# A change to a kernel

A Trainium2 kernel in Tile for eight cores. Each change is traced through the code before it is run; then its result is given, and at the end why.

## The inputs

From the reference program:

~~~python
kernel_name = 'mk_seq_postln_d1_jaxref_r8_02c4b4'
_drawn_inputs = setup_float32
def setup_float32(seed: int=0):
    np.random.seed(seed)
    _w = jnp.asarray
    def _L0_attn_setup():
        import jax, jax.numpy as jnp
        import numpy as np
        DIM = 128
        HEADS = 16
        DIM_HEAD = DIM // HEADS
        LATENT = DIM // 4
        SCALE = DIM_HEAD ** (-0.5)
        key = jax.random.key(0)
        ks = jax.random.split(key, 8)
        B, S = (2, 256)
        init = lambda k, shape, fan_in: jax.random.normal(k, shape, jnp.float32) * fan_in ** (-0.5)
        return {'x': jax.random.normal(ks[0], (B, S, DIM), jnp.float32), 'Wq': init(ks[1], (DIM, DIM), DIM), 'bq': jnp.zeros((DIM,), jnp.float32), 'Wl': init(ks[2], (DIM, LATENT), DIM), 'bl': jnp.zeros((LATENT,), jnp.float32), 'Wk': init(ks[3], (LATENT, DIM), LATENT), 'bk': jnp.zeros((DIM,), jnp.float32), 'Wv': init(ks[4], (LATENT, DIM), LATENT), 'bv': jnp.zeros((DIM,), jnp.float32), 'Wo': init(ks[5], (DIM, DIM), DIM), 'bo': jnp.zeros((DIM,), jnp.float32)}
    _L0_attn_in = _L0_attn_setup()
    def _L0_ffn_setup():
        import jax, jax.numpy as jnp
        import numpy as np
        B, L, H, E, FF, C = (4, 256, 128, 8, 512, 2)
        key = jax.random.key(0)
        ks = jax.random.split(key, 6)
        s = 0.02
        return {'x': jax.random.normal(ks[0], (B, L, H), dtype=jnp.float32), 'Wg': jax.random.normal(ks[1], (H, E), dtype=jnp.float32) * s, 'W1': jax.random.normal(ks[2], (E, H, FF), dtype=jnp.float32) * s, 'b1': jnp.zeros((E, FF), dtype=jnp.float32), 'W2': jax.random.normal(ks[3], (E, FF, H), dtype=jnp.float32) * s, 'b2': jnp.zeros((E, H), dtype=jnp.float32)}
    _L0_ffn_in = _L0_ffn_setup()
    _d = {'L0_attn_x': _L0_attn_in['x'], 'L0_attn_Wq': _L0_attn_in['Wq'], 'L0_attn_bq': _L0_attn_in['bq'], 'L0_attn_Wl': _L0_attn_in['Wl'], 'L0_attn_bl': _L0_attn_in['bl'], 'L0_attn_Wk': _L0_attn_in['Wk'], 'L0_attn_bk': _L0_attn_in['bk'], 'L0_attn_Wv': _L0_attn_in['Wv'], 'L0_attn_bv': _L0_attn_in['bv'], 'L0_attn_Wo': _L0_attn_in['Wo'], 'L0_attn_bo': _L0_attn_in['bo'], 'L0_ffn_Wg': _L0_ffn_in['Wg'], 'L0_ffn_W1': _L0_ffn_in['W1'], 'L0_ffn_b1': _L0_ffn_in['b1'], 'L0_ffn_W2': _L0_ffn_in['W2'], 'L0_ffn_b2': _L0_ffn_in['b2']}
    _x0 = _d['L0_attn_x']
    _d['L0_attn_x'] = jax.random.normal(jax.random.fold_in(jax.random.key(0), 1), (16, 256, 128), dtype=_x0.dtype)
    del _x0
    return _d
def setup_float32(seed=0):
    import zlib
    import numpy as np
    out = dict(_drawn_inputs(seed))
    spreads = {'L0_attn_bq': (0.0, 0.436),
     'L0_attn_bl': (0.0, 0.1),
     'L0_attn_bk': (0.0, 0.8),
     'L0_attn_bv': (0.0, 0.1),
     'L0_attn_bo': (0.0, 0.1),
     'L0_ffn_b1': (0.0, 0.427),
     'L0_ffn_b2': (0.0, 0.1)}
    factors = {}
    for name, (base, spread) in spreads.items():
        noise = np.random.default_rng([zlib.crc32(name.encode()), seed]).standard_normal(out[name].shape)
        drawn = base * np.exp(spread * noise) if base else spread * noise
        out[name] = jnp.asarray(drawn.astype(out[name].dtype))
    for name, factor in factors.items():
        out[name] = (out[name] * factor).astype(out[name].dtype)
    return out
def setup_inputs():
    return {k: jnp.asarray(v).astype(jnp.bfloat16) for k, v in setup_float32(0).items()}
~~~

## The kernel

This version passes the check below.

~~~python
import numpy as np
import ml_dtypes
import concourse.bass as bass
from concourse import mybir
from concourse.libnrt import CoreAddress, get_dma_mask_from_physical, logical_to_physical_core_id
BF16 = mybir.dt.bfloat16
FP16 = mybir.dt.float16
F32 = mybir.dt.float32
ALU = mybir.AluOpType
ACTF = mybir.ActivationFunctionType
AX = mybir.AxisListType
ET = mybir.EngineType
DIM = 128
NH = 16
DH = 8
LAT = 32
E = 8
FF = 512
K_SEL = 1024
EPS = 1e-5
SCALE = DH ** -0.5
NCAND = 16
NITER = 6
GROUPS = [list(range(8))]
def input_shard_spec():
    return {"L0_attn_x": (("core_a", "core_b", "hbm"), None, None)}
def _consts():
    p = np.arange(128)
    ident = np.eye(128, dtype=np.float32)
    cbf = ident.astype(ml_dtypes.bfloat16)
    cols = []
    for v in range(4):
        cols.append(((p % 32) // 8 == v).astype(np.float32))
    c = p % NCAND
    offs = [2.0 * (c + 1) / 17.0 ** (i + 1) for i in range(NITER)] + [np.zeros(128)]
    cols.append(offs[0] - 1.0)
    for i in range(NITER):
        cols.append(offs[i + 1] - offs[i])
    for i in range(NITER):
        cols += [np.full(128, 2.0 / 17.0 ** (i + 1))] * NCAND
    cf = np.stack(cols, axis=1).astype(np.float32)
    cf = np.concatenate([cf, ident], axis=1).astype(np.float32)
    c16 = (p[:, None] % NCAND == np.arange(NCAND)[None, :]).astype(np.float16)
    return cbf, np.ascontiguousarray(cf), c16
def kernel(tc, ins, outs):
    nc = tc.nc
    out = outs[0]
    x_d = ins["L0_attn_x"]
    cbf_np, cf_np, c16_np = _consts()
    cbf_d = nc.inline_tensor(cbf_np, name="k_cbf")
    cf_d = nc.inline_tensor(cf_np, name="k_cf")
    c16_d = nc.inline_tensor(c16_np, name="k_c16")
    NCF = cf_np.shape[1]
    with tc.sbuf_pool(name="w", bufs=1) as wp, tc.sbuf_pool(name="work", bufs=4) as kp, \
            tc.psum_pool(name="small", bufs=1) as smp, tc.manual_schedule(engines={ET.PE, ET.Activation, ET.DVE, ET.Pool, ET.SP}):
        a2a_in = wp.tile([128, 512], F32, name="a2a_in")
        a2a_out = wp.tile([128, 512], F32, name="a2a_out")
        tau_all = wp.tile([1, 8, 1], F32, name="tau_all")
        o_mine = [wp.tile([128, 2, 128], BF16, name=f"o_mine{b}") for b in range(2)]
        o_all = [wp.tile([128, 8, 256], BF16, name=f"o_all{b}") for b in range(2)]
        with tc.collective(replica_groups=GROUPS, shared_outs=[a2a_out[:], tau_all[:], o_all[0][:], o_all[1][:]],
                           sems=4) as cc:
            s_a2a, s_tau, *s_out = cc.sems
            x_sb = wp.tile([128, 4, 128], BF16, name="x_sb")
            cbf = wp.tile([128, 128], BF16, name="cbf")
            ident = cbf[:, 0:128]
            wl = wp.tile([128, 128], BF16, name="wl")
            wq = wp.tile([128, 128], BF16, name="wq")
            wk = wp.tile([128, 128], BF16, name="wk")
            wv = wp.tile([128, 128], BF16, name="wv")
            bl = wp.tile([128, 1], BF16, name="bl")
            bq = wp.tile([128, 1], BF16, name="bq")
            bo = wp.tile([128, 128], BF16, name="bo")
            wo = wp.tile([128, 128], BF16, name="wo")
            cf = wp.tile([128, NCF], F32, name="cf")
            m16 = wp.tile([128, NCAND], FP16, name="m16")
            wg = wp.tile([128, E], BF16, name="wg")
            wg0 = wp.tile([128, E], BF16, name="wg0")
            w1 = wp.tile([128, E, FF], BF16, name="w1")
            w10 = wp.tile([128, E, FF], BF16, name="w10")
            w2 = wp.tile([128, E, 4, 128], BF16, name="w2")
            b2z = wp.tile([128, 4, 128], BF16, name="b2z")
            dum = wp.tile([1, 8], F32, name="dum")
            onesb = wp.tile([128, 128], BF16, name="onesb")
            km = wp.tile([128, 2, 4, 256], BF16, name="km")
            nc.vector.memset(onesb[:], 1.0)
            nc.vector.memset(dum[:], 0.0)
            nc.vector.memset(wk[:], 0.0)
            nc.vector.memset(wv[:], 0.0)
            nc.vector.memset(wl[:, LAT:128], 0.0)
            nc.vector.memset(bl[:], 0.0)
            nc.vector.memset(bl[LAT:LAT + 1, :], 1.0)
            nc.vector.memset(km[:, 0], 0.0)
            def xload(eng, b):
                eng.dma_start(out=x_sb[:, 2 * b:2 * b + 2, :], in_=x_d[b].rearrange("(p i) d -> p i d", i=2))
            xload(nc.sync, 0)
            nc.scalar.dma_start(out=cbf[:], in_=cbf_d[:, :])
            nc.sync.dma_start(out=wl[:, 0:LAT], in_=ins["L0_attn_Wl"][:, :])
            nc.scalar.dma_start(out=wq[:], in_=ins["L0_attn_Wq"][:, :])
            nc.sync.dma_start(out=wk[0:LAT, :], in_=ins["L0_attn_Wk"][:, :])
            nc.scalar.dma_start(out=wk[LAT:LAT + 1, :], in_=ins["L0_attn_bk"][:].unsqueeze(0))
            nc.sync.dma_start(out=cf[:], in_=cf_d[:, :])
            xload(nc.sync, 1)
            nc.gpsimd.dma_start(out=bl[0:LAT, :], in_=ins["L0_attn_bl"][:].unsqueeze(1))
            nc.gpsimd.dma_start(out=bq[:], in_=ins["L0_attn_bq"][:].unsqueeze(1))
            nc.gpsimd.dma_start(out=wv[0:LAT, :], in_=ins["L0_attn_Wv"][:, :])
            nc.gpsimd.dma_start(out=wv[LAT:LAT + 1, :], in_=ins["L0_attn_bv"][:].unsqueeze(0))
            vmask = cf[:, 0:4]
            C0 = 4
            C1 = C0 + 1 + NITER
            C2 = C1 + NITER * NCAND
            identf = cf[:, C2:C2 + 128]
            nc.scalar.activation(dum[:], dum[:], ACTF.Exp)
            gbh = wp.tile([128, 128], BF16, name="gbh")
            gb = wp.tile([128, 4, E], F32, name="gb")
            ones_f = wp.tile([1, 128], F32, name="ones_f")
            mhalf = wp.tile([128, 4], F32, name="mhalf")
            half = wp.tile([128, 1], F32, name="half")
            latT = wp.tile([128, 512], BF16, name="latT")
            vaug = wp.tile([128, 4, NH, DH + 1], BF16, name="vaug")
            ht = wp.tile([128, 4, 128], BF16, name="ht")
            nc.vector.memset(vaug[:, :, :, DH:DH + 1], 1.0)
            nc.vector.memset(ht[:, :, 0:1], 1.0)
            nc.vector.memset(bo[:], 0.0)
            nc.vector.memset(gbh[:], 0.0)
            nc.gpsimd.memset(mhalf[:], -0.5)
            nc.gpsimd.memset(half[:], 0.5)
            nc.gpsimd.memset(km[:, 1], 0.0)
            nc.gpsimd.memset(ones_f[:], 1.0)
            nc.gpsimd.memset(b2z[:], 0.0)
            nc.gpsimd.memset(w10[0:1, :, :], 0.0)
            nc.sync.dma_start(out=wo[:], in_=ins["L0_attn_Wo"][:, :])
            nc.sync.dma_start(out=bo[0:1, :], in_=ins["L0_attn_bo"][:].unsqueeze(0))
            nc.sync.dma_start(out=m16[:], in_=c16_d[:, :])
            nc.sync.dma_start(out=wg[:], in_=ins["L0_ffn_Wg"][:, :])
            nc.sync.dma_start(out=wg0[:], in_=ins["L0_ffn_Wg"][0:1, :].broadcast_to([128, E]))
            W1 = ins["L0_ffn_W1"]
            nc.sync.dma_start(out=w1[0:1, :, :], in_=ins["L0_ffn_b1"][:, :].unsqueeze(0))
            for g in range(2):
                es = slice(4 * g, 4 * g + 4)
                nc.sync.dma_start(out=w1[1:128, es, :], in_=W1[es, 1:128, :].rearrange("e h f -> h e f"))
                nc.sync.dma_start(out=w10[1:128, es, :],
                                  in_=W1[es, 0:1, :].rearrange("e h f -> h e f").broadcast_to([127, 4, FF]))
            for g in range(2):
                es = slice(4 * g, 4 * g + 4)
                nc.sync.dma_start(out=w2[:, es], in_=ins["L0_ffn_W2"][es].rearrange("e (c p) h -> p e c h", p=128))
            for t in range(4):
                nc.sync.dma_start(out=b2z[8 * t:8 * t + 8, t, :], in_=ins["L0_ffn_b2"][:, :])
            xT = wp.tile([128, 512], BF16, name="xT")
            qT = wp.tile([128, 512], BF16, name="qT")
            qm = wp.tile([128, 2, 4, 256], BF16, name="qm")
            h_sb = wp.tile([128, 4, 128], BF16, name="h_sb")
            hT = wp.tile([128, 4, 128], BF16, name="hT")
            def tok(b):
                return slice(b * 256, (b + 1) * 256)
            def warm(n, tag):
                w_ps = smp.tile([128, 128], F32, name="w_ps", tag=tag)
                for _ in range(n):
                    nc.tensor.matmul(w_ps[:], lhsT=onesb[:], rhs=onesb[:], start=True, stop=True)
            def proj_x(b, tag):
                t_ps = smp.tile([128, 256], BF16, name="t_ps", tag=tag)
                for i in range(2):
                    nc.tensor.transpose(t_ps[:, i * 128:(i + 1) * 128], x_sb[:, 2 * b + i, :], ident)
                nc.vector.tensor_copy(xT[:, tok(b)], t_ps[:])
            def proj_lat(b, tag):
                lat_ps = smp.tile([128, 256], F32, name="lat_ps", tag=tag)
                nc.tensor.matmul(lat_ps[:], lhsT=wl[:], rhs=xT[:, tok(b)], start=True, stop=True)
                nc.vector.tensor_scalar(latT[:, tok(b)], lat_ps[:], bl[:], None, op0=ALU.add)
            def proj_q(b, dst, eng):
                nc.tensor.matmul(dst, lhsT=wq[:], rhs=xT[:, tok(b)], start=True, stop=True)
                if eng is nc.scalar:
                    nc.scalar.activation(qT[:, tok(b)], dst, ACTF.Identity, bias=bq[:])
                else:
                    nc.vector.tensor_scalar(qT[:, tok(b)], dst, bq[:], None, op0=ALU.add)
            def proj_k(b, dst):
                nc.tensor.matmul(dst, lhsT=wk[:], rhs=latT[:, tok(b)], start=True, stop=True)
            def rows_k(b, src, r, eng):
                rows = slice(32 * r, 32 * r + 32)
                if eng is nc.scalar:
                    nc.scalar.copy(km[rows, b, r, :], src[rows, :])
                else:
                    nc.vector.tensor_copy(km[rows, b, r, :], src[rows, :])
            def mask_q(b, v):
                nc.vector.tensor_scalar(qm[:, b, v, :], qT[:, tok(b)], vmask[:, v:v + 1], None, op0=ALU.mult)
            def proj_v(b, tag):
                v_ps = smp.tile([128, 2, 128], F32, name="v_ps", tag=tag)
                for i in range(2):
                    t = 2 * b + i
                    nc.tensor.matmul(v_ps[:, i, :], lhsT=latT[:, t * 128:(t + 1) * 128], rhs=wv[:],
                                     start=True, stop=True)
                nc.vector.tensor_copy(vaug[:, 2 * b:2 * b + 2, :, 0:DH],
                                      v_ps[:].rearrange("p t (h d) -> p t h d", h=NH))
            UNITS = [(b, jb, rp, vp) for b in range(2) for jb in range(2) for vp in range(2) for rp in range(2)]
            s_tiles, p_tiles, pvs = {}, {}, {}
            def scores(g):
                b, jb, rp, vp = UNITS[g]
                s_ps = bigp.tile([128, 2, 2, 256], F32, name="s_ps", tag="bg")
                s_tiles[g] = s_ps
                for ri in range(2):
                    nc.tensor.matmul(s_ps[:, ri], lhsT=km[:, b, 2 * rp + ri, jb * 128:(jb + 1) * 128],
                                     rhs=qm[:, b, 2 * vp:2 * vp + 2, :], start=True, stop=True)
            def expo(g):
                pt = kp.tile([128, 2, 2, 256], BF16, name="pt")
                p_tiles[g] = pt
                nc.scalar.activation(pt[:], s_tiles.pop(g)[:], ACTF.Exp, scale=SCALE)
            def pvmul(g):
                b, jb, rp, vp = UNITS[g]
                blk = 2 * b + jb
                first = g % 8 == 0
                if first:
                    pvs[b] = smp.tile([128, 2, NH, DH + 1], F32, name="pv", tag="B" if b == 0 else "A")
                pv, pt = pvs[b], p_tiles.pop(g)
                for ri in range(2):
                    for vi in range(2):
                        h = 4 * (2 * rp + ri) + 2 * vp + vi
                        for ib in range(2):
                            nc.tensor.matmul(pv[:, ib, h, :], lhsT=pt[:, ri, vi, ib * 128:(ib + 1) * 128],
                                             rhs=vaug[:, blk, h, :], start=first, stop=(jb == 1),
                                             skip_group_check=True)
                            first = False
            ats, ys, mvs, rss = {}, {}, {}, {}
            def att_norm(b):
                pv = pvs.pop(b)
                rec = kp.tile([128, 2, NH], F32, name="rec")
                nc.vector.reciprocal(rec[:], pv[:, :, :, DH])
                at = kp.tile([128, 2, 128], BF16, name="at")
                nc.vector.tensor_tensor(at[:].rearrange("p i (h d) -> p i h d", h=NH), pv[:, :, :, 0:DH],
                                        rec[:].unsqueeze(3).broadcast_to([128, 2, NH, DH]), op=ALU.mult)
                ats[b] = at
            def att_res(b, tag):
                y_ps = smp.tile([128, 2, 128], F32, name="y_ps", tag=tag)
                ys[b] = y_ps
                for i in range(2):
                    nc.tensor.matmul(y_ps[:, i, :], lhsT=ident, rhs=x_sb[:, 2 * b + i, :], start=(i == 0), stop=False,
                                     skip_group_check=True)
                    nc.tensor.matmul(y_ps[:, i, :], lhsT=onesb[:], rhs=bo[:], start=False, stop=False,
                                     skip_group_check=True)
            def att_T(b, tag):
                aT_ps = smp.tile([128, 2, 128], BF16, name="aT_ps", tag=tag)
                for i in range(2):
                    nc.tensor.transpose(aT_ps[:, i, :], ats[b][:, i, :], ident)
                aT = kp.tile([128, 2, 128], BF16, name="aT")
                nc.vector.tensor_copy(aT[:], aT_ps[:])
                ats[b] = aT
            def att_out(b):
                aT = ats.pop(b)
                for i in range(2):
                    nc.tensor.matmul(ys[b][:, i, :], lhsT=aT[:, i, :], rhs=wo[:], start=False, stop=True,
                                     skip_group_check=True)
            def ln_stats(src, key):
                st = kp.tile([128, 2, 6], F32, name="st")
                mv = kp.tile([128, 2, 2], F32, name="mv")
                for i in range(2):
                    nc.vector.bn_stats(st[:, i, :], src[:, i, :])
                for i in range(2):
                    nc.vector.bn_aggr(mv[:, i, :], st[:, i, :])
                ve = kp.tile([128, 2], F32, name="ve")
                nc.vector.tensor_scalar(ve[:], mv[:, :, 1], EPS, None, op0=ALU.add)
                rs = kp.tile([128, 2], F32, name="rs")
                nc.gpsimd.tensor_tensor(rs[:], ve[:], mhalf[:, 0:2], op=ALU.pow)
                mvs[key], rss[key] = mv, rs
            def att_ht(b):
                for i in range(2):
                    nc.vector.tensor_scalar(ht[:, 2 * b + i, 1:128], ys[b][:, i, 1:128], mvs[b][:, i, 0:1],
                                            rss[b][:, i:i + 1], op0=ALU.subtract, op1=ALU.mult)
            def att_h(b):
                for i in range(2):
                    nc.vector.tensor_scalar(h_sb[:, 2 * b + i, :], ys[b][:, i, :], mvs[b][:, i, 0:1],
                                            rss[b][:, i:i + 1], op0=ALU.subtract, op1=ALU.mult)
            def ht_T(b, tag):
                hT_ps = smp.tile([128, 2, 128], BF16, name="hT_ps", tag=tag)
                for i in range(2):
                    nc.tensor.transpose(hT_ps[:, i, :], ht[:, 2 * b + i, :], ident)
                nc.vector.tensor_copy(hT[:, 2 * b:2 * b + 2, :], hT_ps[:])
            hTf = hT[:].rearrange("p t k -> p (t k)")
            def logits(b, tag):
                l_ps = smp.tile([128, 256], F32, name="l_ps", tag=tag)
                nc.tensor.matmul(l_ps[:], lhsT=wgr[:].rearrange("p e c -> p (e c)"), rhs=hTf[:, tok(b)],
                                 start=True, stop=True)
                nc.vector.tensor_copy(a2a_in[:, tok(b)], l_ps[:])
            lt = wp.tile([128, 4, E], F32, name="lt")
            def logits_T(b, tag):
                lt_ps = smp.tile([128, 2, E], F32, name="lt_ps", tag=tag)
                for i in range(2):
                    t = 2 * b + i
                    nc.tensor.matmul(lt_ps[:, i, :], lhsT=a2a_in[:, t * 128:(t + 1) * 128],
                                     rhs=identf.rearrange("p (e c) -> p e c", c=NCAND)[:, :, 0],
                                     start=True, stop=True)
                nc.vector.tensor_copy(lt[:, 2 * b:2 * b + 2, :], lt_ps[:])
            wgp = wp.tile([128, E], BF16, name="wgp")
            wgr = wp.tile([128, E, NCAND], BF16, name="wgr")
            w1p = wp.tile([128, E, FF], BF16, name="w1p")
            sq = wp.tile([128, E], BF16, name="sq")
            bnd2 = wp.tile([128, 1], F32, name="bnd2")
            bnd = wp.tile([128, 1], F32, name="bnd")
            off = wp.tile([128, 1 + NITER], F32, name="off")
            stp = wp.tile([128, NITER, NCAND + 1], F32, name="stp")
            def prep_gate(tag):
                nc.vector.tensor_sub(wgp[:], wg[:], wg0[:])
                nc.vector.tensor_copy(wgr[:], wgp[:].unsqueeze(2).broadcast_to([128, E, NCAND]))
                nc.vector.tensor_mul(sq[:], wg[:], wg[:])
                nrm_ps = smp.tile([128, E], F32, name="nrm_ps", tag=tag)
                nc.tensor.matmul(nrm_ps[:], lhsT=onesb[:], rhs=sq[:], start=True, stop=True)
                nc.vector.tensor_reduce(bnd2[:], nrm_ps[:], axis=AX.X, op=ALU.max)
                nc.vector.tensor_scalar(bnd2[:], bnd2[:], 128.0 * 1.05, 1e-12, op0=ALU.mult, op1=ALU.add)
                nc.gpsimd.tensor_tensor(bnd[:], bnd2[:], half[:], op=ALU.pow)
            def prep_steps():
                nc.vector.tensor_scalar(off[:], cf[:, C0:C1], bnd[:], None, op0=ALU.mult)
                nc.vector.tensor_scalar(stp[:, :, 0:NCAND], cf[:, C1:C2].rearrange("p (i c) -> p i c", c=NCAND),
                                        bnd[:], None, op0=ALU.mult)
            def prep_w1(e):
                nc.vector.tensor_sub(w1p[:, e, :], w1[:, e, :], w10[:, e, :])
            FU = [(b, e) for b in range(2) for e in range(E)]
            u_tiles, h_tiles, y2s = {}, {}, {}
            ysb = wp.tile([128, E, 4, 128], BF16, name="ysb")
            def ffn1(f, half_):
                b, e = FU[f]
                if half_ == 0:
                    u_tiles[f] = fp.tile([128, 4, 256], F32, name="u_ps", tag="u")
                for c in (2 * half_, 2 * half_ + 1):
                    nc.tensor.matmul(u_tiles[f][:, c, :], lhsT=w1p[:, e, c * 128:(c + 1) * 128], rhs=hTf[:, tok(b)],
                                     start=True, stop=True)
            def gelu(f):
                hid = kp.tile([128, 4, 256], BF16, name="hid")
                h_tiles[f] = hid
                nc.scalar.activation(hid[:], u_tiles.pop(f)[:], ACTF.Gelu)
            def ffn2(f, i):
                b, e = FU[f]
                if i == 0:
                    y2s[f] = fp.tile([128, 2, 128], F32, name="y2", tag="y2")
                hid = h_tiles[f]
                for c in range(4):
                    nc.tensor.matmul(y2s[f][:, i, :], lhsT=hid[:, c, i * 128:(i + 1) * 128], rhs=w2[:, e, c, :],
                                     start=(c == 0), stop=(c == 3))
            def ffn_ev(f):
                b, e = FU[f]
                y2 = y2s.pop(f)
                if f in GATED:
                    for i in range(2):
                        nc.vector.tensor_scalar(ysb[:, e, 2 * b + i, :], y2[:, i, :], gb[:, 2 * b + i, e:e + 1], None,
                                                op0=ALU.mult)
                elif f % 4 == 3:
                    nc.scalar.copy(ysb[:, e, 2 * b:2 * b + 2, :], y2[:])
                else:
                    nc.vector.tensor_copy(ysb[:, e, 2 * b:2 * b + 2, :], y2[:])
            cmp = wp.tile([128, 512], FP16, name="cmp")
            srch = {}
            def search_init():
                n_ps = smp.tile([128, NCAND + 1], F32, name="n_ps", tag="B")
                nc.vector.memset(n_ps[:, NCAND:NCAND + 1], 1e9)
                srch["n"] = n_ps
                srch["cand"] = off[:, 0:1]
            def search_count(it):
                cnt = kp.tile([128, 1], FP16, name="cnt")
                with nc.allow_low_precision(reason="counts up to 512 are exact in fp16"):
                    nc.vector.tensor_scalar(cmp[:], a2a_out[:], srch["cand"], 0.0, op0=ALU.is_ge, op1=ALU.add,
                                            accum_out=cnt[:])
                srch["cnt"] = cnt
                nc.vector.tensor_add(stp[:, it, NCAND:NCAND + 1], srch["cand"], off[:, it + 1:it + 2])
            def search_sum(it):
                nc.tensor.matmul(srch["n"][:, 0:NCAND], lhsT=srch["cnt"][:].broadcast_to([128, 128]), rhs=m16[:],
                                 start=True, stop=True)
            def search_update(it):
                ge = kp.tile([128, NCAND + 1], F32, name="ge")
                cand = kp.tile([128, 1], F32, name="cand")
                nc.vector.scalar_tensor_tensor(ge[:], srch["n"][:], float(K_SEL) - 0.5, stp[:, it, :],
                                               op0=ALU.is_ge, op1=ALU.mult, accum_out=cand[:])
                srch["cand"] = cand[:]
            def search_send():
                inc = cc.remote_dma_broadcast_einops(tau_all[:], srch["cand"][0:1, :], remote_sem=s_tau,
                                                     repeat="R p f -> S p R f")
                cc.wait_inc(s_tau, inc, acquire=[tau_all[:]])
            sg = wp.tile([128, 4, E], F32, name="sg")
            gT = wp.tile([128, 128], BF16, name="gT")
            zs = {}
            def gate_sig():
                nc.scalar.activation(sg[:], lt[:], ACTF.Tanh, scale=0.5)
                nc.vector.tensor_scalar(sg[:], sg[:], 0.5, 0.5, op0=ALU.mult, op1=ALU.add)
            def gates():
                tb_ps = smp.tile([128, E], F32, name="tb_ps", tag="A")
                nc.tensor.matmul(tb_ps[:], lhsT=ones_f[:], rhs=tau_all[:].rearrange("p r f -> p (r f)"),
                                 start=True, stop=True)
                gm = wp.tile([128, 4, E], F32, name="gm")
                nc.vector.tensor_tensor(gm[:], lt[:], tb_ps[:].unsqueeze(1).broadcast_to([128, 4, E]), op=ALU.is_ge)
                nc.vector.tensor_tensor(gb[:], gm[:], sg[:], op=ALU.mult)
                nc.gpsimd.tensor_copy(gbh[:, 0:32].rearrange("p (t e) -> p t e", e=E), gb[:])
            def gates_T():
                gT_ps = smp.tile([128, 128], BF16, name="gT_ps", tag="A")
                nc.tensor.transpose(gT_ps[:], gbh[:], ident)
                nc.vector.tensor_copy(gT[:], gT_ps[:])
            dgs = {}
            def diag(t, e, eng):
                dg = dgp.tile([128, 128], BF16, name="dg", tag=f"dg{t}_{e}")
                dgs[t, e] = dg
                if eng == "v":
                    nc.vector.tensor_scalar(dg[:], ident, gb[:, t, e:e + 1], None, op0=ALU.mult)
                elif eng == "p":
                    nc.gpsimd.tensor_scalar(dg[:], ident, gb[:, t, e:e + 1], 1.0, op0=ALU.mult, op1=ALU.mult)
                else:
                    nc.scalar.activation(dg[:], ident, ACTF.Copy, scale=gb[:, t, e:e + 1])
            def comb_start(b, tag):
                z_ps = smp.tile([128, 2, 128], F32, name="z_ps", tag=tag)
                zs[b] = z_ps
                for i in range(2):
                    t = 2 * b + i
                    nc.tensor.matmul(z_ps[:, i, :], lhsT=ident, rhs=h_sb[:, t, :], start=(i == 0), stop=False,
                                     skip_group_check=True)
                    nc.tensor.matmul(z_ps[:, i, :], lhsT=gT[:], rhs=b2z[:, t, :], start=False, stop=False,
                                     skip_group_check=True)
            def comb(b, i, e, last):
                t = 2 * b + i
                lhsT = ident if 8 * b + e in GATED else dgs[t, e][:]
                nc.tensor.matmul(zs[b][:, i, :], lhsT=lhsT, rhs=ysb[:, e, t, :], start=False, stop=last,
                                 skip_group_check=True)
            def final(b):
                z = zs[b]
                for i in range(2):
                    nc.vector.tensor_scalar(o_mine[b][:, i, :], z[:, i, :], mvs[2 + b][:, i, 0:1],
                                            rss[2 + b][:, i:i + 1], op0=ALU.subtract, op1=ALU.mult)
            def phys(arm, r):
                return logical_to_physical_core_id(arm.logical - arm.logical % 8 + r, arm.node_id_4)
            def deliver():
                ov = out[:, :, :].rearrange("(r b) (p i) d -> b p r (i d)", r=8, b=2, i=2)
                for arm in tc.SwitchCoreId([ET.Pool, ET.SP, ET.Activation], n=512):
                    me = arm.logical % 8
                    if me == 0:
                        for b in range(2):
                            nc.scalar.dma_start(out=ov[b][:, 0], in_=o_mine[b][:].rearrange("p t h -> p (t h)"))
                        for b in range(2):
                            inc = sum(get_dma_mask_from_physical(phys(arm, r), phys(arm, 0)).bit_count()
                                      for r in range(1, 8))
                            cc.wait_inc(s_out[b], inc, acquire=[o_all[b][:]])
                            nc.sync.dma_start(out=ov[b][:, 1:5], in_=o_all[b][:, 1:5])
                            nc.scalar.dma_start(out=ov[b][:, 5:8], in_=o_all[b][:, 5:8])
                    else:
                        to = CoreAddress.from_physical(phys(arm, 0))
                        for b in range(2):
                            cc.remote_dma(o_all[b][:, me, :], o_mine[b][:].rearrange("p t h -> p (t h)"),
                                          remote_sem=s_out[b], pid=to.pnc, routing_id=to.rid,
                                          dma_engine_mask=get_dma_mask_from_physical(phys(arm, me), phys(arm, 0)))
            with tc.psum_pool(name="big", bufs=3) as bigp:
                warm(21, "B")
                proj_x(0, "A")
                q0 = bigp.tile([128, 256], F32, name="q0", tag="bg")
                k0 = bigp.tile([128, 256], F32, name="k0", tag="bg")
                warm(4, "B")
                proj_lat(0, "A")
                proj_q(0, q0[:], nc.scalar)
                warm(4, "B")
                proj_k(0, k0[:])
                mask_q(0, 0)
                mask_q(0, 1)
                rows_k(0, k0, 0, nc.vector)
                rows_k(0, k0, 1, nc.scalar)
                warm(9, "B")
                scores(0)
                rows_k(0, k0, 2, nc.vector)
                rows_k(0, k0, 3, nc.vector)
                proj_v(0, "A")
                scores(1)
                mask_q(0, 2)
                mask_q(0, 3)
                def side(g):
                    if g == 0:
                        proj_x(1, "A")
                    elif g == 1:
                        proj_lat(1, "A")
                    elif g == 2:
                        q1 = smp.tile([128, 256], F32, name="q1", tag="A")
                        proj_q(1, q1[:], nc.vector)
                        for v in range(4):
                            mask_q(1, v)
                    elif g == 3:
                        proj_v(1, "A")
                    elif g == 4:
                        k1 = smp.tile([128, 256], F32, name="k1", tag="A")
                        proj_k(1, k1[:])
                        for r in range(4):
                            rows_k(1, k1, r, nc.vector)
                    elif g == 6:
                        prep_gate("A")
                        prep_steps()
                    elif g == 7:
                        att_norm(0)
                    elif g == 8:
                        att_T(0, "B")
                    elif g == 9:
                        att_res(0, "B")
                        att_out(0)
                        ln_stats(ys[0], 0)
                        prep_w1(0)
                        prep_w1(1)
                        att_ht(0)
                        att_h(0)
                        prep_w1(2)
                    elif g == 13:
                        ht_T(0, "B")
                    elif g == 14:
                        logits(0, "B")
                        prep_w1(3)
                        prep_w1(4)
                def keep_warm(n):
                    w_ps = bigp.tile([128, 128], F32, name="w_ps", tag="bg")
                    for _ in range(n):
                        nc.tensor.matmul(w_ps[:], lhsT=onesb[:], rhs=onesb[:], start=True, stop=True)
                for g in range(16):
                    expo(g)
                    if g + 2 < 16:
                        scores(g + 2)
                    pvmul(g)
                    side(g)
                    if g == 14:
                        keep_warm(8)
            with tc.psum_pool(name="ffn", bufs=2, reuse_waits="tile") as fp, tc.sbuf_pool(name="dgp", bufs=1) as dgp:
                nc.scalar.activation(dum[:], dum[:], ACTF.Gelu)
                GATED = {14, 15}
                ev = []
                def at(t, fn, *a):
                    ev.append((t, len(ev), fn, a))
                T0, TF = 2.3, 1.06
                at(0, att_res, 1, "B")
                at(0, att_norm, 1)
                at(0.1, ffn1, 0, 0)
                at(0.35, ffn1, 0, 1)
                at(1.2, att_T, 1, "A")
                at(1.3, ffn1, 1, 0)
                at(1.65, att_out, 1)
                at(1.85, ffn1, 1, 1)
                at(2.0, ln_stats, ys, 1)
                at(3.5, att_ht, 1)
                at(4.25, ht_T, 1, "A")
                at(4.75, att_h, 1)
                at(4.7, logits, 1, "A")
                def send_logits():
                    inc = cc.remote_dma_broadcast_einops(a2a_out[:], a2a_in[:], remote_sem=s_a2a,
                                                         rearrange="R (S c) f -> S (R c) f")
                    cc.wait_inc(s_a2a, inc, acquire=[a2a_out[:]])
                at(5.2, send_logits)
                at(2.9, prep_w1, 5)
                at(5.45, prep_w1, 6)
                at(5.9, prep_w1, 7)
                at(5.6, logits_T, 0, "A")
                at(5.9, logits_T, 1, "A")
                at(5.3, search_init)
                at(7.5, gate_sig)
                TS, TI = 6.9, 1.47
                for it in range(NITER):
                    at(TS + TI * it, search_count, it)
                    at(TS + TI * it + .74, search_sum, it)
                    at(TS + TI * it + 1.15, search_update, it)
                TE = TS + TI * NITER
                at(TE, search_send)
                TG = TE + 1.6
                at(TG, gates)
                at(TG + .6, gates_T)
                for f in range(16):
                    base = T0 + TF * f
                    at(base - 1.0, gelu, f)
                    if f + 2 < 16:
                        at(base, ffn1, f + 2, 0)
                        at(base + .26, ffn1, f + 2, 1)
                    at(base + .53, ffn2, f, 0)
                    at(base + .79, ffn2, f, 1)
                    at(base + 1.25, ffn_ev, f)
                def diags(b, e0, e1, engs):
                    k = 0
                    for e in range(e0, e1):
                        if 8 * b + e in GATED:
                            continue
                        for i in range(2):
                            diag(2 * b + i, e, engs[k % len(engs)])
                            k += 1
                def combine(b, e0, e1):
                    for e in range(e0, e1):
                        for i in range(2):
                            comb(b, i, e, e == E - 1)
                TZ = T0 + TF * 16 + .4
                at(TG + .6, diags, 0, 0, 4, "vpv")
                at(TG + 1.0, comb_start, 0, "A")
                at(TG + 1.3, diags, 0, 4, 8, "vpv")
                at(TG + 1.5, combine, 0, 0, 4)
                at(TG + 2.1, combine, 0, 4, 8)
                at(TZ - .6, diags, 1, 0, 6, "avapav")
                at(TZ, comb_start, 1, "B")
                at(TZ + .1, combine, 1, 0, 6)
                at(TZ + .3, combine, 1, 6, 8)
                at(max(TG + 2.8, TZ), ln_stats, zs, 0)
                at(max(TG + 2.8, TZ) + 1, ln_stats, zs, 1)
                at(max(TG + 2.8, TZ) + 1.5, final, 0)
                at(max(TG + 2.8, TZ) + 2, final, 1)
                ev.sort(key=lambda q: (q[0], q[1]))
                for _, _, fn, a in ev:
                    if fn is ln_stats:
                        a = (a[0][a[1]], a[1] + (2 if a[0] is zs else 0))
                    fn(*a)
                deliver()
~~~

## The check

Each version is built for the chip and then run in the instruction-level simulator with its race detector on. The run must end, and the outputs must be finite and agree with the reference within bounds. A version can fail by a data race, a semaphore race, a deadlock, NaN or inf, wrong values, a read of memory that it has not written, or a refusal by the build. The simulator fills memory that was never written with NaN and refuses most reads of bytes that still belong to an earlier tile. Tile gives a tile its slot at its first write; tiles of one tag take their slots in the order in which the code first writes them, while other ready work may be reordered; a deadlock over slots is found when the kernel is built.

## Change 1, to the kernel above

~~~diff
--- before.py
+++ after.py
@@ -55,7 +55,7 @@
             tc.psum_pool(name="small", bufs=1) as smp, tc.manual_schedule(engines={ET.PE, ET.Activation, ET.DVE, ET.Pool, ET.SP}):
         a2a_in = wp.tile([128, 512], F32, name="a2a_in")
         a2a_out = wp.tile([128, 512], F32, name="a2a_out")
-        tau_all = wp.tile([1, 8, 1], F32, name="tau_all")
+        tau_all = wp.tile([128, 8, 1], F32, name="tau_all")
         o_mine = [wp.tile([128, 2, 128], BF16, name=f"o_mine{b}") for b in range(2)]
         o_all = [wp.tile([128, 8, 256], BF16, name=f"o_all{b}") for b in range(2)]
         with tc.collective(replica_groups=GROUPS, shared_outs=[a2a_out[:], tau_all[:], o_all[0][:], o_all[1][:]],
@@ -113,7 +113,6 @@
             nc.scalar.activation(dum[:], dum[:], ACTF.Exp)
             gbh = wp.tile([128, 128], BF16, name="gbh")
             gb = wp.tile([128, 4, E], F32, name="gb")
-            ones_f = wp.tile([1, 128], F32, name="ones_f")
             mhalf = wp.tile([128, 4], F32, name="mhalf")
             half = wp.tile([128, 1], F32, name="half")
             latT = wp.tile([128, 512], BF16, name="latT")
@@ -126,7 +125,6 @@
             nc.gpsimd.memset(mhalf[:], -0.5)
             nc.gpsimd.memset(half[:], 0.5)
             nc.gpsimd.memset(km[:, 1], 0.0)
-            nc.gpsimd.memset(ones_f[:], 1.0)
             nc.gpsimd.memset(b2z[:], 0.0)
             nc.gpsimd.memset(w10[0:1, :, :], 0.0)
             nc.sync.dma_start(out=wo[:], in_=ins["L0_attn_Wo"][:, :])
@@ -279,14 +277,13 @@
                                  start=True, stop=True)
                 nc.vector.tensor_copy(a2a_in[:, tok(b)], l_ps[:])
             lt = wp.tile([128, 4, E], F32, name="lt")
-            def logits_T(b, tag):
-                lt_ps = smp.tile([128, 2, E], F32, name="lt_ps", tag=tag)
-                for i in range(2):
-                    t = 2 * b + i
-                    nc.tensor.matmul(lt_ps[:, i, :], lhsT=a2a_in[:, t * 128:(t + 1) * 128],
+            def logits_T(tag):
+                lt_ps = smp.tile([128, 4, E], F32, name="lt_ps", tag=tag)
+                for t in range(4):
+                    nc.tensor.matmul(lt_ps[:, t, :], lhsT=a2a_in[:, t * 128:(t + 1) * 128],
                                      rhs=identf.rearrange("p (e c) -> p e c", c=NCAND)[:, :, 0],
                                      start=True, stop=True)
-                nc.vector.tensor_copy(lt[:, 2 * b:2 * b + 2, :], lt_ps[:])
+                nc.vector.tensor_copy(lt[:], lt_ps[:])
             wgp = wp.tile([128, E], BF16, name="wgp")
             wgr = wp.tile([128, E, NCAND], BF16, name="wgr")
             w1p = wp.tile([128, E, FF], BF16, name="w1p")
@@ -367,7 +364,7 @@
                                                op0=ALU.is_ge, op1=ALU.mult, accum_out=cand[:])
                 srch["cand"] = cand[:]
             def search_send():
-                inc = cc.remote_dma_broadcast_einops(tau_all[:], srch["cand"][0:1, :], remote_sem=s_tau,
+                inc = cc.remote_dma_broadcast_einops(tau_all[:], srch["cand"], remote_sem=s_tau,
                                                      repeat="R p f -> S p R f")
                 cc.wait_inc(s_tau, inc, acquire=[tau_all[:]])
             sg = wp.tile([128, 4, E], F32, name="sg")
@@ -377,11 +374,8 @@
                 nc.scalar.activation(sg[:], lt[:], ACTF.Tanh, scale=0.5)
                 nc.vector.tensor_scalar(sg[:], sg[:], 0.5, 0.5, op0=ALU.mult, op1=ALU.add)
             def gates():
-                tb_ps = smp.tile([128, E], F32, name="tb_ps", tag="A")
-                nc.tensor.matmul(tb_ps[:], lhsT=ones_f[:], rhs=tau_all[:].rearrange("p r f -> p (r f)"),
-                                 start=True, stop=True)
                 gm = wp.tile([128, 4, E], F32, name="gm")
-                nc.vector.tensor_tensor(gm[:], lt[:], tb_ps[:].unsqueeze(1).broadcast_to([128, 4, E]), op=ALU.is_ge)
+                nc.vector.tensor_tensor(gm[:], lt[:], tau_all[:].rearrange("p r f -> p (r f)").unsqueeze(1).broadcast_to([128, 4, E]), op=ALU.is_ge)
                 nc.vector.tensor_tensor(gb[:], gm[:], sg[:], op=ALU.mult)
                 nc.gpsimd.tensor_copy(gbh[:, 0:32].rearrange("p (t e) -> p t e", e=E), gb[:])
             def gates_T():
@@ -484,33 +478,25 @@
                         att_norm(0)
                     elif g == 8:
                         att_T(0, "B")
+                        prep_w1(0)
                     elif g == 9:
                         att_res(0, "B")
                         att_out(0)
                         ln_stats(ys[0], 0)
-                        prep_w1(0)
                         prep_w1(1)
+                        prep_w1(2)
                         att_ht(0)
                         att_h(0)
-                        prep_w1(2)
                     elif g == 13:
                         ht_T(0, "B")
                     elif g == 14:
                         logits(0, "B")
-                        prep_w1(3)
-                        prep_w1(4)
-                def keep_warm(n):
-                    w_ps = bigp.tile([128, 128], F32, name="w_ps", tag="bg")
-                    for _ in range(n):
-                        nc.tensor.matmul(w_ps[:], lhsT=onesb[:], rhs=onesb[:], start=True, stop=True)
                 for g in range(16):
                     expo(g)
                     if g + 2 < 16:
                         scores(g + 2)
                     pvmul(g)
                     side(g)
-                    if g == 14:
-                        keep_warm(8)
             with tc.psum_pool(name="ffn", bufs=2, reuse_waits="tile") as fp, tc.sbuf_pool(name="dgp", bufs=1) as dgp:
                 nc.scalar.activation(dum[:], dum[:], ACTF.Gelu)
                 GATED = {14, 15}
@@ -529,28 +515,29 @@
                 at(2.0, ln_stats, ys, 1)
                 at(3.5, att_ht, 1)
                 at(4.25, ht_T, 1, "A")
-                at(4.75, att_h, 1)
+                at(6.0, att_h, 1)
                 at(4.7, logits, 1, "A")
                 def send_logits():
                     inc = cc.remote_dma_broadcast_einops(a2a_out[:], a2a_in[:], remote_sem=s_a2a,
                                                          rearrange="R (S c) f -> S (R c) f")
                     cc.wait_inc(s_a2a, inc, acquire=[a2a_out[:]])
-                at(5.2, send_logits)
+                at(5.9, send_logits)
+                at(1.05, prep_w1, 3)
+                at(1.7, prep_w1, 4)
                 at(2.9, prep_w1, 5)
-                at(5.45, prep_w1, 6)
-                at(5.9, prep_w1, 7)
-                at(5.6, logits_T, 0, "A")
-                at(5.9, logits_T, 1, "A")
-                at(5.3, search_init)
-                at(7.5, gate_sig)
-                TS, TI = 6.9, 1.47
+                at(2.95, prep_w1, 6)
+                at(6.2, prep_w1, 7)
+                at(8.3, logits_T, "A")
+                at(6.1, search_init)
+                at(9.5, gate_sig)
+                TS, TI = 7.4, 1.47
                 for it in range(NITER):
                     at(TS + TI * it, search_count, it)
                     at(TS + TI * it + .74, search_sum, it)
                     at(TS + TI * it + 1.15, search_update, it)
                 TE = TS + TI * NITER
                 at(TE, search_send)
-                TG = TE + 1.6
+                TG = TE + 1.9
                 at(TG, gates)
                 at(TG + .6, gates_T)
                 for f in range(16):
~~~

### Trace

1. The hunks, in order.
- `tau_all` goes from `[1, 8, 1]` to `[128, 8, 1]` F32, still one of `shared_outs`.
- `ones_f` and its Pool memset are removed.
- `logits_T(tag)` does four matmuls into one `lt_ps` `[128, 4, 8]` F32 (128 bytes per partition), then one copy to all of `lt`.
- `search_send` sends `srch["cand"]` `[128, 1]` instead of row 0.
- `gates` loses `tb_ps` (tag A) and reads `tau_all` directly.
- `prep_w1(0..2)` move within g = 8 and 9; `prep_w1(3)` and `(4)` leave g = 14; `keep_warm` (tag `bg`) is removed.
- Event times: `att_h` 1 to 6.0, `send_logits` 5.9, `prep_w1` 3, 4, 6, 7 at 1.05, 1.7, 2.95, 6.2, `logits_T` 8.3, `search_init` 6.1, `gate_sig` 9.5, TS = 7.4, TG = TE + 1.9.

2. Shape of the tau exchange. The pattern is `"R p f -> S p R f"`; the source is now p = 128, f = 1, and the destination is p = 128, R = 8, f = 1, which matches `tau_all[:]`. Each of eight sources fills one column on all 128 partitions, so every element that `gates` reads is written. The increment is the call's own return value, passed to `cc.wait_inc(s_tau, inc, acquire=[tau_all[:]])`, so no constant is left stale. The free bytes stay at 8 × 4 = 32 per partition, so SBUF does not grow.

3. Does any earlier access to `tau_all` collide with a peer's early write? The printed code touches it only in `search_send` and `gates`. `gates` comes after the acquire. The source `cand` is the sixth allocation of a four-slot tag and no later `cand` follows, so nothing overwrites it under the send.

4. Is `cand` the same threshold on every partition? It starts as `off[:, 0:1]`, built from `offs[0] - 1.0`, which depends on `p % 16`. So partitions do hold different candidates during the search, and sending all rows is suspicious. Follow an update: `stp[:, it, 16]` = `cand` + `off[it+1]`, with `off[it+1]` = (offs[it+1] − offs[it]) × `bnd`, plus the number of passing candidates times the step. Column 16 of `n_ps` holds 1e9, so its compare is always 1 and this base is added.
- it = 0: `cand` is low + offs[0]; the offset is swapped for offs[1].
- it = 3: offs[3] is swapped for offs[4].
- it = 5: offs[5] is swapped for `np.zeros(128)`.
After the last trip the per-partition offset is gone and only the lower bound remains. The counts agree on all partitions, because `search_sum` uses `cnt` broadcast to 128 columns as `lhsT`; `bnd` agrees because `nrm_ps` comes from the all-ones matmul. What is left is rounding.

5. Can that rounding matter? The final step is 2·bnd/17^6, about 8e-8 of `bnd`, near an fp32 ulp. Different partitions can therefore disagree by a few ulps. With `Wg` scaled by 0.02, `bnd` is about 2.6 and logits spread about 0.23, so 4096 logits near the quartile lie roughly 1.7e-4 apart, against a few 1e-7 of rounding. Usually only the single 1024th token of an expert could flip, and row 0's rounding carried that same exposure. The check's bounds are not printed; a flip of at most about one (token, expert) pair per expert is a small residual risk.

6. Is the new compare legal? `gm` takes `lt` `[128,4,8]` and `tau_all` viewed as `[128,8]`, unsqueezed and broadcast to `[128,4,8]`, both F32 in SBUF from full 128-partition tiles. Partition p of `lt` is a token and column r an expert, and `tau_all[p, r]` is rank r's value, as the former ones-matmul produced. The Trainium skill's VectorE page warns of two SBUF inputs starting in different quadrants; both start at partition 0. `ones_f` has no other reader.

7. `logits_T`: four `start=True` matmuls share one bank. Per the Trainium skill's PSUM page, `first_mm` clears bits of the bank, not data; each group is a single matmul into disjoint columns, so nothing accumulates and earlier columns keep their data. `a2a_in` is complete after `logits(1)` at 4.7. `lt` is written at 8.3 and first read by `gate_sig` at 9.5.

8. Tag B, one slot. `y_ps` of b = 1 is written at 0 and 1.65 and read at 2.0, 3.5 and now 6.0 by `att_h`. `n_ps` takes B at `search_init`, 6.1. Had `att_h` sorted after it, a slot cycle would follow; 6.0 < 6.1 avoids it. The next B tile is `comb_start(1)` at TZ = 2.3 + 16.96 + 0.4 = 19.66, after the last update at 7.4 + 7.35 + 1.15 = 15.9.

9. Tag A: `att_norm(1)` reads `pv` at 0, then 1.2, 4.25, 4.7, `logits_T` 8.3, `gates_T` 18.72, `comb_start(0)` 19.12. Each former tile's readers are called in the same function as its write or before the next tile. Removing `tb_ps` only shortens the chain.

10. `w1p` before its readers. `ffn1(0)` at 0.1 uses e = 0 and `ffn1(1)` at 1.3 uses e = 1; both, and e = 2, are prepared in g = 8 and 9. Then e = 3 is read at 3.36 (prepared 1.05), e = 4 at 4.42 (1.7), e = 5 at 5.48 (2.9), e = 6 at 6.54 (2.95), and e = 7 at 7.60 (6.2). All are written first in the traced order, so no read sees unwritten `w1p`.

11. The gated experts against the later TG. TE = 7.4 + 6 × 1.47 = 16.22, so TG = 18.12. `ffn_ev(14)` runs at 2.3 + 14.84 + 1.25 = 18.39 and `ffn_ev(15)` at 19.45; both read `gb`, written by `gates` at 18.12. The margin is 0.27, but the order holds. Had TG passed 18.39, `gb` would be read unwritten.

12. The combine tail. `diags(0,0,4)` 18.72, `diags(1,0,6)` 19.06, `comb_start(0)` 19.12, `diags(0,4,8)` 19.42, `combine(0,0,4)` 19.62, `comb_start(1)` 19.66, `combine(1,0,6)` 19.76, `combine(1,6,8)` 19.96, `combine(0,4,8)` 20.22, `ln_stats` 20.92 and 21.92. Each `dgs` key exists before its `comb`. `zs[0]` and `zs[1]` sit in tags A and B, separate banks, so interleaved accumulation does not clear the other's bits.

13. Search and Pool order. `send_logits` at 5.9 precedes `search_count(0)` at 7.4, with its wait. DVE meets the `lt` copy at 8.3 between the count (7.4) and the update (8.55); PE meets `search_sum` at 8.14 before `logits_T`. Both follow the same list, so no cross wait. The Pool `pow` for `rs` of key 1 is at 2.0, before either send. `keep_warm` had no reader, and its tile only turned the `bg` slots.

14. Weighing. No certain fault was found. The riskiest new access is each token's read of its own partition's tau; it closes on `offs` ending in `np.zeros(128)`, which removes the partition-dependent offset, leaving only ulp differences. Next is `gb` in `ffn_ev(14)`, closed by 18.12 < 18.39. The forecast is a pass, with wrong values at the threshold as the leading remaining risk.

Verdict before the run: it passes the check (chance of passing: 90 in 100).

### Result

The version passed the check.

## Why change 1 passed

A near version deadlocked:

~~~text
concourse.bass_interp.DeadlockException: Deadlock detected!
Tile n_ps_679 (needed by I-680, InstMemset from kernel.py::347) is waiting for a slot of tag 'B' of pool 'small' (bufs=1); all of that tag's slots are held by y_ps_568.
If the tiles on a line above must be live at the same time, raise bufs= for their tag or give some of them another tag.
Core 0, ins I-681, InstTensorScalarPtr from kernel.py::266 deadlocked waiting for instruction I-680, InstMemset from kernel.py::347 to start in instruction I-681
Core 0, ins I-682, InstTensorScalarPtr from kernel.py::266 deadlocked waiting for instruction I-681, InstTensorScalarPtr from kernel.py::266 to start in instruction I-682
[cut]
~~~

From that version to this one:

~~~diff
--- before.py
+++ after.py
@@ -529,5 +529,5 @@
                 at(6.2, prep_w1, 7)
                 at(8.3, logits_T, "A")
-                at(5.95, search_init)
+                at(6.1, search_init)
                 at(9.5, gate_sig)
                 TS, TI = 7.4, 1.47
~~~

Tag `B` of pool `small` has `bufs=1`, so two tiles in turn share one slot. `ys[1]` (a `y_ps`) takes it in `att_res(1, "B")` at 0, and `att_h(1)` is its last reader. Change 1 delays that reader from 4.75 to 6.0. The next `B` tile is `n_ps`, first written by `nc.vector.memset(n_ps[:, NCAND:NCAND + 1], 1e9)` in `search_init`. Both are DVE instructions, and `tc.manual_schedule` names `ET.DVE`, so they stand in the order of the event list.

`at(6.1, search_init)` puts the memset after the two `tensor_scalar` calls of `att_h`. `y_ps` is released first, and the slot turns over.

With `at(5.95, search_init)` the memset came first. The message says `n_ps_679`, needed by memset I-680, waits for tag `B`, held by `y_ps_568`. I-681 waits for I-680 to start, and I-682 for I-681. These two are the pair in `att_h`, which sorts just after 5.95: both name `kernel.py::266`, and counting back from the diff's hunk that starts at new line 277, that is the `tensor_scalar` line of `att_h`. The memset waited for a slot that only instructions queued behind it could free. The rule comes from the code and the message. In the kernel before the change, 4.75 against 5.3 kept the same order.

On a chip. No chip run of this version is shown, and a pass in the simulator leaves that open.

The trace in hindsight. The forecast was right. Step 8 decided it: it compared `att_h` at 6.0 with `search_init` at 6.1 on tag `B` and named the slot cycle that the near version then met, although step 14 ranks other risks higher.

Step 13's "so no cross wait" holds only in the sense of no cycle: PE's `search_sum` waits for DVE's count, and DVE's `search_update` waits for that sum, but these waits form no cycle.

The recounted times TE 16.22, TG 18.12, TZ 19.66 and 18.39 for `ffn_ev(14)` agree with the code. Step 5's doubt about a flipped token is settled only as far as the outputs stayed within bounds on this input. The check's bounds are not printed, so the pass does not show that no token flipped.

To carry over. When a change delays the last reader of a tile in a one-slot tag, compare its place in the engine's order with the first write of the next tile of that tag, here `att_h` at 6.0 against the memset in `search_init` on the same DVE queue.
